# A change to a kernel

A Trainium2 kernel in Tile for eight cores. Each change is traced through the code before it is run; then its result is given, and at the end why.

## The inputs

From the reference program:

~~~python
kernel_name = 'mk_seq_postln_d1_jaxref_r8_f91312'
~~~

The reference program's inputs, by name, type and shape, before any split over the cores:

~~~text
L0_attn_X: bfloat16 [16, 512, 128]
L0_attn_Wq: bfloat16 [128, 128]
L0_attn_bq: bfloat16 [128]
L0_attn_Wk: bfloat16 [128, 128]
L0_attn_bk: bfloat16 [128]
L0_attn_Wv: bfloat16 [128, 128]
L0_attn_bv: bfloat16 [128]
L0_ffn_gate_weight: bfloat16 [8, 128]
L0_ffn_gate_bias: bfloat16 [8]
L0_ffn_up_weights: bfloat16 [8, 64, 128]
L0_ffn_down_weights: bfloat16 [8, 128, 64]
L0_ffn_shared_up_weight: bfloat16 [256, 128]
L0_ffn_shared_down_weight: bfloat16 [128, 256]
~~~

## The kernel

This version passes the check below.

~~~python
import math
import numpy as np
import ml_dtypes
import concourse.bass as bass
import concourse.tile as tile
from concourse import mybir
from concourse.libnrt import ArmIdentity, PhysicalAddress, get_dma_mask_from_physical
BF = mybir.dt.bfloat16
F32 = mybir.dt.float32
ACT = mybir.ActivationFunctionType
ALU = mybir.AluOpType
AX = mybir.AxisListType
NB = 2
S = 512
E = 128
EPS = 1e-5
def input_shard_spec():
    return {"L0_attn_X": (("core_a", "core_b", "hbm"), None, None)}
def _root_of(arm):
    chip = int(arm) // 8 * 8
    for k in range(chip, chip + 8):
        other = ArmIdentity(k, n=128)
        if other.logical % 8 == 0:
            return other.pa
    raise AssertionError
def kernel(tc, ins, outs):
    nc = tc.nc
    out = outs[0]
    X = ins["L0_attn_X"]
    ident = np.eye(E)
    center = np.eye(E) - 1.0 / E
    mask = np.where(np.arange(E)[:, None] > np.arange(E)[None, :], -1e30, 0.0)
    table = np.concatenate([ident, center, mask], axis=1).astype(ml_dtypes.bfloat16)
    table_d = nc.inline_tensor(table, name="consts_tbl")
    off = np.tile(-(np.arange(8) % 4) * 1e-30, (128, 1)).astype(np.float32)
    off_d = nc.inline_tensor(off, name="off_tbl")
    with (
        tc.tile_pool(name="const", bufs=1) as cp,
        tc.tile_pool(name="work", bufs=2) as wp,
        tc.tile_pool(name="gate", bufs=2) as gp,
        tc.tile_pool(name="psum", bufs=1, space=bass.MemoryType.PSUM) as pp,
    ):
        def ps(name, tag, bufs, shape=(128, 512), dt=F32):
            return pp.tile(list(shape), dt, name=name, tag=tag, bufs=bufs)
        x_sb = [cp.tile([128, 4, E], BF, name=f"x_sb{b}") for b in range(NB)]
        cst = cp.tile([128, 3 * E], BF, name="cst")
        wq = cp.tile([E, E], BF, name="wq")
        wk = cp.tile([E, E], BF, name="wk")
        wv = cp.tile([E, E], BF, name="wv")
        bk = cp.tile([E, 1], BF, name="bk")
        bv = cp.tile([E, 1], BF, name="bv")
        gw = cp.tile([8, E], BF, name="gw")
        gb = cp.tile([128, 8], BF, name="gb")
        offs = cp.tile([128, 8], F32, name="offs")
        up = cp.tile([128, 4, E], BF, name="up")
        dn = cp.tile([E, 8, 64], BF, name="dn")
        sup = cp.tile([128, 2, E], BF, name="sup")
        sdn = cp.tile([E, 256], BF, name="sdn")
        nc.sync.dma_start(out=x_sb[0][:], in_=X[0].rearrange("(p k) e -> p k e", k=4))
        nc.scalar.dma_start(out=cst[:], in_=table_d[:, :])
        nc.sync.dma_start(out=wq[:], in_=ins["L0_attn_Wq"][:, :])
        nc.scalar.dma_start(out=wk[:], in_=ins["L0_attn_Wk"][:, :])
        nc.sync.dma_start(out=x_sb[1][:], in_=X[1].rearrange("(p k) e -> p k e", k=4))
        nc.scalar.dma_start(out=wv[:], in_=ins["L0_attn_Wv"][:, :])
        nc.gpsimd.dma_start(out=bk[:], in_=ins["L0_attn_bk"][:].unsqueeze(1))
        nc.gpsimd.dma_start(out=bv[:], in_=ins["L0_attn_bv"][:].unsqueeze(1))
        nc.sync.dma_start(
            out=up[:],
            in_=ins["L0_ffn_up_weights"].rearrange("e i h -> (e i) h").rearrange("(p c) h -> p c h", c=4),
        )
        nc.sync.dma_start(
            out=sup[:], in_=ins["L0_ffn_shared_up_weight"].rearrange("(p c) h -> p c h", c=2)
        )
        nc.gpsimd.dma_start(out=gw[:], in_=ins["L0_ffn_gate_weight"][:, :])
        nc.gpsimd.dma_start(out=gb[:], in_=ins["L0_ffn_gate_bias"][:].partition_broadcast(128))
        nc.gpsimd.dma_start(out=offs[:], in_=off_d[:, :])
        nc.sync.dma_start(out=dn[:], in_=ins["L0_ffn_down_weights"].rearrange("e h i -> h e i"))
        nc.sync.dma_start(out=sdn[:], in_=ins["L0_ffn_shared_down_weight"][:, :])
        idn = cst[:, 0:E]
        cen = cst[:, E : 2 * E]
        msk = cst[:, 2 * E : 3 * E]
        ones1 = cp.tile([1, E], BF, name="ones1")
        onesE = cp.tile([E, 1], BF, name="onesE")
        nc.vector.memset(ones1[:], 1.0)
        nc.vector.memset(onesE[:], 1.0 / E)
        powers = {}
        for value in (-0.5, -0.25, 0.5):
            powers[value] = cp.tile([128, 1], F32, name=f"pow{len(powers)}")
            nc.vector.memset(powers[value][:], value)
        def power(value, shape):
            ap = powers[value][:]
            while len(ap.shape) < len(shape):
                ap = ap.unsqueeze(1)
            return ap.to_broadcast(shape)
        scale = 1.0 / math.sqrt(E)
        mm = nc.tensor.matmul
        xT = [cp.tile([E, S], BF, name=f"xT{b}") for b in range(NB)]
        def transpose_x(b):
            t = ps("xtp", "tp", 2, (128, 4, E), BF)
            for k in range(4):
                nc.tensor.transpose(t[:, k, :], x_sb[b][:, k, :], idn)
            nc.vector.tensor_copy(out=xT[b][:].rearrange("e (p k) -> e k p", k=4), in_=t[:])
        aT = cp.tile([E, E], BF, name="aT")
        cb = cp.tile([E, 1], F32, name="cb")
        wvc = cp.tile([E, E], BF, name="wvc")
        bvc = cp.tile([1, 4, E], BF, name="bvc")
        upT = cp.tile([E, 6, 128], BF, name="upT")
        gT = cp.tile([E, 8], BF, name="gT")
        dnc = cp.tile([128, 6, E], BF, name="dnc")
        def prep_qk():
            t = ps("w_ps", "tp", 2)
            mm(t[:, 0:E], lhsT=wk[:], rhs=wq[:], start=True, stop=True)
            mm(t[:, E : E + 1], lhsT=wq[:], rhs=bk[:], start=True, stop=True)
            nc.vector.tensor_scalar(aT[:], t[:, 0:E], scale, None, ALU.mult)
            nc.vector.tensor_scalar(cb[:], t[:, E : E + 1], scale, None, ALU.mult)
        def prep_v():
            t = ps("w_ps", "tp", 2)
            mm(t[:, 0:E], lhsT=wv[:], rhs=cen, start=True, stop=True)
            mm(t[0:1, E : 2 * E], lhsT=bv[:], rhs=cen, start=True, stop=True)
            nc.vector.tensor_copy(out=wvc[:], in_=t[:, 0:E])
            nc.vector.tensor_copy(
                out=bvc[:], in_=t[0:1, E : 2 * E].unsqueeze(1).to_broadcast([1, 4, E])
            )
        def prep_up():
            t = ps("u_ps", "tp", 2, (128, 4, E), BF)
            for c in range(4):
                nc.tensor.transpose(t[:, c, :], up[:, c, :], idn)
            nc.scalar.copy(upT[:, 0:4, :], t[:])
            t = ps("u_ps", "tp", 2, (128, 4, E), BF)
            for c in range(2):
                nc.tensor.transpose(t[:, c, :], sup[:, c, :], idn)
            nc.tensor.transpose(t[:, 2, 0:8], gw[:], cst[0:8, 0:8])
            nc.scalar.copy(upT[:, 4:6, :], t[:, 0:2, :])
            nc.scalar.copy(gT[:], t[:, 2, 0:8])
        def prep_down():
            t = ps("d_ps", "tp", 2, (128, 4, E))
            flat = dn[:].rearrange("h e i -> h (e i)")
            for c in range(4):
                mm(t[:, c, :], lhsT=flat[:, c::4], rhs=cen, start=True, stop=True)
            nc.scalar.copy(dnc[:, 0:4, :], t[:])
            t = ps("d_ps", "tp", 2, (128, 4, E))
            for c in range(2):
                mm(t[:, c, :], lhsT=sdn[:, c::2], rhs=cen, start=True, stop=True)
            nc.scalar.copy(dnc[:, 4:6, :], t[:, 0:2, :])
        hT = [cp.tile([E, S], BF, name=f"hT{b}") for b in range(NB)]
        stat = [cp.tile([128, 4, 9], F32, name=f"stat{b}") for b in range(NB)]
        def attention(b):
            t = ps("y_ps", "mm", 5)
            mm(t[:], lhsT=aT[:], rhs=xT[b][:], start=True, stop=True)
            yT = wp.tile([E, S], BF, name="yT")
            nc.scalar.activation(yT[:], t[:], ACT.Identity, bias=cb[:])
            v = ps("v_ps", "mm", 5, (128, 4, E))
            mm(v[:].rearrange("p k e -> p (k e)"), lhsT=ones1[:], rhs=bvc[:].rearrange("p k e -> p (k e)"), start=True, stop=False, skip_group_check=True)
            for j in range(4):
                mm(v[:, j, :], lhsT=xT[b][:, j * E : (j + 1) * E], rhs=wvc[:], start=False, stop=j == 3, skip_group_check=True)
            nm = wp.tile([128, 4], F32, name="nm")
            z = wp.tile([128, 4], F32, name="z")
            P = []
            for j in range(4):
                n = S - j * E
                s = ps("s_ps", "mm", 5)
                mm(s[:, 0:n], lhsT=yT[:, j * E : (j + 1) * E], rhs=xT[b][:, j * E :], start=True, stop=False)
                mm(s[:, 0:E], lhsT=idn, rhs=msk, start=False, stop=True)
                nc.vector.tensor_reduce(nm[:, j : j + 1], s[:, 0:n], AX.X, ALU.max, negate=True)
                p = wp.tile([128, n], BF, name=f"p{j}")
                nc.scalar.activation(p[:], s[:, 0:n], ACT.Exp, bias=nm[:, j : j + 1], accum_out=z[:, j : j + 1])
                P.append(p)
            rz = wp.tile([128, 4], F32, name="rz")
            nc.vector.reciprocal(rz[:], z[:])
            vz = wp.tile([128, 4, E], BF, name="vz")
            nc.vector.tensor_tensor(vz[:], v[:], rz[:].unsqueeze(2).to_broadcast([128, 4, E]), ALU.mult)
            h = ps("h_ps", "mm", 5)
            mm(h[:], lhsT=cen, rhs=xT[b][:], start=True, stop=False)
            for j in range(4):
                mm(h[:, j * E :], lhsT=vz[:, j, :], rhs=P[j][:], start=False, stop=j == 3)
            nc.vector.tensor_copy(out=hT[b][:], in_=h[:])
            hL = wp.tile([E, S], BF, name="hL")
            nc.vector.tensor_tensor(hL[:], h[:], hT[b][:], ALU.subtract)
            sq = wp.tile([E, S], BF, name="sq")
            nc.scalar.activation(sq[:], h[:], ACT.Square)
            g = ps("g_ps", "tp", 2, (128, 4, 9))
            for k in range(4):
                mm(g[:, k, 0:8], lhsT=hT[b][:, k::4], rhs=gT[:], start=True, stop=False)
                mm(g[:, k, 0:8], lhsT=hL[:, k::4], rhs=gT[:], start=False, stop=True)
            for k in range(4):
                mm(g[:, k, 8:9], lhsT=sq[:, k::4], rhs=onesE[:], start=True, stop=True)
            nc.vector.tensor_copy(out=stat[b][:], in_=g[:])
        cw = [cp.tile([128, 4, 8], BF, name=f"cw{b}") for b in range(NB)]
        sw = [cp.tile([128, 4, 1], BF, name=f"sw{b}") for b in range(NB)]
        eps2 = [cp.tile([128, 4], F32, name=f"eps2{b}") for b in range(NB)]
        def routing(b):
            T = 4
            var = stat[b][:, :, 8]
            eng = nc.vector
            def tile_(name, *shape):
                return gp.tile([128, T, *shape], F32, name=name)
            rstd = tile_("rstd", 1)
            ve = tile_("ve", 1)
            nc.vector.tensor_scalar(ve[:, :, 0], var, EPS, None, ALU.add)
            nc.gpsimd.tensor_tensor(rstd[:], ve[:], power(-0.5, [128, T, 1]), ALU.pow)
            nc.gpsimd.tensor_tensor(sw[b][:], ve[:], power(-0.25, [128, T, 1]), ALU.pow)
            nc.vector.tensor_scalar(eps2[b][:], ve[:, :, 0], EPS, None, ALU.mult)
            l = tile_("l", 8)
            eng.tensor_tensor(l[:], stat[b][:, :, 0:8], rstd[:].to_broadcast([128, T, 8]), ALU.mult)
            ex = tile_("ex", 8)
            nc.scalar.activation(ex[:], l[:], ACT.Exp, scale=-1.0)
            eng.tensor_scalar(ex[:], ex[:], 1.0, None, ALU.add)
            sc = tile_("sc", 8)
            nc.vector.reciprocal(sc[:], ex[:])
            sfc = tile_("sfc", 8)
            eng.tensor_tensor(sfc[:], sc[:], gb[:].unsqueeze(1).to_broadcast([128, T, 8]), ALU.add)
            pr = sfc[:].rearrange("p t (g a k) -> p t g a k", g=2, a=2)
            mx = tile_("mx", 2, 2)
            mn = tile_("mn", 2, 2)
            eng.tensor_tensor(mx[:], pr[:, :, :, :, 0], pr[:, :, :, :, 1], ALU.max)
            eng.tensor_tensor(mn[:], pr[:, :, :, :, 0], pr[:, :, :, :, 1], ALU.min)
            top = tile_("top", 2, 2)
            lo = tile_("lo", 2)
            lm = tile_("lm", 2)
            eng.tensor_tensor(top[:, :, 0, :], mx[:, :, :, 0], mx[:, :, :, 1], ALU.max)
            eng.tensor_tensor(lo[:], mx[:, :, :, 0], mx[:, :, :, 1], ALU.min)
            eng.tensor_tensor(lm[:], mn[:, :, :, 0], mn[:, :, :, 1], ALU.max)
            eng.tensor_tensor(top[:, :, 1, :], lo[:], lm[:], ALU.max)
            gs = tile_("gs", 2)
            eng.tensor_tensor(gs[:], top[:, :, 0, :], top[:, :, 1, :], ALU.add)
            gm = tile_("gm", 2)
            eng.tensor_tensor(gm[:, :, 0], gs[:, :, 0], gs[:, :, 1], ALU.is_ge)
            eng.tensor_tensor(gm[:, :, 1], gs[:, :, 0], gs[:, :, 1], ALU.is_lt)
            mk = tile_("mk", 2, 4)
            eng.tensor_tensor(
                mk[:], sfc[:].rearrange("p t (g a) -> p t g a", g=2),
                gm[:].unsqueeze(3).to_broadcast([128, T, 2, 4]), ALU.mult,
            )
            mkf = mk[:].rearrange("p t g a -> p t (g a)")
            eng.tensor_tensor(mkf, mkf, offs[:].unsqueeze(1).to_broadcast([128, T, 8]), ALU.add)
            ts = tile_("ts", 2, 2)
            eng.tensor_tensor(ts[:], top[:], gm[:].unsqueeze(2).to_broadcast([128, T, 2, 2]), ALU.mult)
            t12 = tile_("t12", 2)
            eng.tensor_tensor(t12[:], ts[:, :, :, 0], ts[:, :, :, 1], ALU.add)
            th = tile_("th", 1)
            nc.vector.scalar_tensor_tensor(th[:, :, 0], t12[:, :, 0], 0.0, t12[:, :, 1], ALU.min, ALU.max)
            eng.tensor_scalar(th[:], th[:], -1e-30, None, ALU.max)
            sel = tile_("sel", 8)
            eng.tensor_tensor(sel[:], mkf, th[:].to_broadcast([128, T, 8]), ALU.is_ge)
            eng.tensor_tensor(sel[:], sel[:], sc[:], ALU.mult)
            den = tile_("den", 1)
            nc.vector.tensor_reduce(den[:, :, 0], sel[:], AX.X, ALU.add)
            nc.vector.tensor_scalar(den[:], den[:], 1e-20, None, ALU.add)
            nc.vector.reciprocal(den[:], den[:])
            eng.tensor_tensor(den[:], den[:], rstd[:], ALU.mult)
            eng.tensor_tensor(sel[:], sel[:], den[:].to_broadcast([128, T, 8]), ALU.mult)
            nc.vector.tensor_scalar(sel[:], sel[:], 2.5, None, ALU.mult)
            nc.gpsimd.tensor_tensor(cw[b][:], sel[:], power(0.5, [128, T, 8]), ALU.pow)
        o_sb = [cp.tile([128, 4, E], BF, name=f"o_sb{b}") for b in range(NB)]
        def ffn(b):
            cwr = wp.tile([128, 4, 8, 16], BF, name="cwr")
            nc.gpsimd.tensor_copy(out=cwr[:], in_=cw[b][:].unsqueeze(3).to_broadcast([128, 4, 8, 16]))
            wr = ps("wr_ps", "wgt", 1)
            for k in range(4):
                mm(
                    wr[:, k * E : (k + 1) * E],
                    lhsT=cwr[:, k].rearrange("p e i -> p (e i)"), rhs=idn, start=True, stop=True,
                )
            wrs = wp.tile([128, S], BF, name="wrs")
            nc.scalar.copy(wrs[:].rearrange("p (t k) -> p k t", k=4), wr[:].rearrange("p (k t) -> p k t", k=4))
            ws = ps("wr_ps", "wgt", 1)
            for k in range(4):
                mm(ws[:, k * E : (k + 1) * E], lhsT=sw[b][:, k, :].to_broadcast([128, 128]), rhs=idn, start=True, stop=True)
            wss = wp.tile([128, S], BF, name="wss")
            nc.scalar.copy(wss[:].rearrange("p (t k) -> p k t", k=4), ws[:].rearrange("p (k t) -> p k t", k=4))
            zc = ps("zc", "mm", 5, (128, 4, E))
            for k in range(4):
                mm(zc[:, k, :], lhsT=hT[b][:, k::4], rhs=idn, start=k == 0, stop=False, skip_group_check=True)
            for c in range(6):
                u = ps("u2_ps", "mm", 5)
                mm(u[:], lhsT=upT[:, c, :], rhs=hT[b][:], start=True, stop=True)
                q = wp.tile([128, S], BF, name="q", bufs=3)
                nc.vector.scalar_tensor_tensor(q[:], u[:], 0.0, (wrs if c < 4 else wss)[:], ALU.max, ALU.mult)
                q2 = wp.tile([128, S], BF, name="q2", bufs=3)
                nc.scalar.activation(q2[:], q[:], ACT.Square)
                for k in range(4):
                    mm(zc[:, k, :], lhsT=q2[:, k::4], rhs=dnc[:, c, :], start=False, stop=c == 5, skip_group_check=True)
            v2 = wp.tile([128, 4], F32, name="v2")
            junk = wp.tile([128, E], BF, name="junk")
            for k in range(4):
                nc.scalar.activation(junk[:], zc[:, k, :], ACT.Square, scale=1.0 / math.sqrt(E), accum_out=v2[:, k : k + 1])
            r2 = wp.tile([128, 4], F32, name="r2")
            nc.vector.tensor_tensor(r2[:], v2[:], eps2[b][:], ALU.add)
            nc.gpsimd.tensor_tensor(r2[:], r2[:], power(-0.5, [128, 4]), ALU.pow)
            nc.vector.tensor_tensor(o_sb[b][:], zc[:], r2[:].unsqueeze(2).to_broadcast([128, 4, E]), ALU.mult)
        transpose_x(0)
        prep_qk()
        prep_v()
        transpose_x(1)
        prep_up()
        prep_down()
        attention(0)
        routing(0)
        attention(1)
        ffn(0)
        routing(1)
        ffn(1)
        recv = [[cp.tile([128, 4, E], BF, name=f"recv{r}_{b}") for b in range(NB)] for r in range(8)]
        shared = [recv[r][b][:] for r in range(1, 8) for b in range(NB)]
        outv = out.rearrange("(r b) (p k) e -> r b p k e", b=NB, k=4)
        with tc.collective(replica_groups=[list(range(8))], shared_outs=shared, sems=NB) as cc:
            for arm in tc.SwitchCoreId([mybir.EngineType.Pool, mybir.EngineType.SP], n=128):
                rank = arm.logical % 8
                root = _root_of(arm)
                if rank:
                    mask_ = get_dma_mask_from_physical(arm.pa.phys, root.phys)
                    for b in range(NB):
                        cc.remote_dma(
                            recv[rank][b][:], o_sb[b][:], remote_sem=cc.sems[b],
                            pid=root.pnc, routing_id=root.rid, dma_engine_mask=mask_,
                        )
                else:
                    cc.wait_entry_barrier(synchronizes=[])
                    for b in range(NB):
                        nc.sync.dma_start(out=outv[0, b], in_=o_sb[b][:])
                    for b in range(NB):
                        total = 0
                        chip = int(arm) // 8 * 8
                        for k in range(chip, chip + 8):
                            if k != int(arm):
                                total += bin(get_dma_mask_from_physical(k, root.phys)).count("1")
                        cc.wait_inc(cc.sems[b], total, acquire=[recv[r][b][:] for r in range(1, 8)])
                        for r in range(1, 8):
                            nc.sync.dma_start(out=outv[r, b], in_=recv[r][b][:])
~~~

## The check

Each version is built for the chip and then run in the instruction-level simulator with its race detector on. The run must end, and the outputs must be finite and agree with the reference within bounds. A version can fail by a data race, a semaphore race, a deadlock, NaN or inf, wrong values, a read of memory that it has not written, or a refusal by the build. The simulator fills memory that was never written with NaN and refuses most reads of bytes that still belong to an earlier tile. Tile gives a tile its slot at its first write; tiles of one tag take their slots in the order in which the code first writes them, while other ready work may be reordered; a deadlock over slots is found when the kernel is built.

## Change 1, to the kernel above

~~~diff
--- before.py
+++ after.py
@@ -1,6 +1,4 @@
 import math
-import numpy as np
-import ml_dtypes
 import concourse.bass as bass
 import concourse.tile as tile
 from concourse import mybir
@@ -27,13 +25,6 @@
     nc = tc.nc
     out = outs[0]
     X = ins["L0_attn_X"]
-    ident = np.eye(E)
-    center = np.eye(E) - 1.0 / E
-    mask = np.where(np.arange(E)[:, None] > np.arange(E)[None, :], -1e30, 0.0)
-    table = np.concatenate([ident, center, mask], axis=1).astype(ml_dtypes.bfloat16)
-    table_d = nc.inline_tensor(table, name="consts_tbl")
-    off = np.tile(-(np.arange(8) % 4) * 1e-30, (128, 1)).astype(np.float32)
-    off_d = nc.inline_tensor(off, name="off_tbl")
     with (
         tc.tile_pool(name="const", bufs=1) as cp,
         tc.tile_pool(name="work", bufs=2) as wp,
@@ -42,8 +33,23 @@
     ):
         def ps(name, tag, bufs, shape=(128, 512), dt=F32):
             return pp.tile(list(shape), dt, name=name, tag=tag, bufs=bufs)
+        idn = cp.tile([128, E], BF, name="idn")
+        cen = cp.tile([128, E], BF, name="cen")
+        msk = cp.tile([128, E], BF, name="msk")
+        ones = cp.tile([128, S], BF, name="ones")
+        onesE = cp.tile([E, 1], BF, name="onesE")
+        offs = cp.tile([128, 8], F32, name="offs")
+        nc.vector.memset(ones[:], 1.0)
+        nc.vector.memset(cen[:], -1.0 / E)
+        nc.vector.memset(msk[:], 0.0)
+        nc.vector.memset(onesE[:], 1.0 / E)
+        half = cp.tile([128, 1], F32, name="half")
+        nc.vector.memset(half[:], -0.5)
+        for a in range(4):
+            nc.vector.memset(offs[:, a::4], -a * 1e-30)
+        act_in = cp.tile([1, 1], F32, name="act_in")
+        nc.scalar.activation(act_in[:], half[0:1, :], ACT.Exp)
         x_sb = [cp.tile([128, 4, E], BF, name=f"x_sb{b}") for b in range(NB)]
-        cst = cp.tile([128, 3 * E], BF, name="cst")
         wq = cp.tile([E, E], BF, name="wq")
         wk = cp.tile([E, E], BF, name="wk")
         wv = cp.tile([E, E], BF, name="wv")
@@ -51,19 +57,16 @@
         bv = cp.tile([E, 1], BF, name="bv")
         gw = cp.tile([8, E], BF, name="gw")
         gb = cp.tile([128, 8], BF, name="gb")
-        offs = cp.tile([128, 8], F32, name="offs")
         up = cp.tile([128, 4, E], BF, name="up")
         dn = cp.tile([E, 8, 64], BF, name="dn")
         sup = cp.tile([128, 2, E], BF, name="sup")
         sdn = cp.tile([E, 256], BF, name="sdn")
         nc.sync.dma_start(out=x_sb[0][:], in_=X[0].rearrange("(p k) e -> p k e", k=4))
-        nc.scalar.dma_start(out=cst[:], in_=table_d[:, :])
-        nc.sync.dma_start(out=wq[:], in_=ins["L0_attn_Wq"][:, :])
-        nc.scalar.dma_start(out=wk[:], in_=ins["L0_attn_Wk"][:, :])
+        nc.scalar.dma_start(out=wq[:], in_=ins["L0_attn_Wq"][:, :])
+        nc.sync.dma_start(out=wk[:], in_=ins["L0_attn_Wk"][:, :])
         nc.sync.dma_start(out=x_sb[1][:], in_=X[1].rearrange("(p k) e -> p k e", k=4))
+        nc.scalar.dma_start(out=bk[:], in_=ins["L0_attn_bk"][:].unsqueeze(1))
         nc.scalar.dma_start(out=wv[:], in_=ins["L0_attn_Wv"][:, :])
-        nc.gpsimd.dma_start(out=bk[:], in_=ins["L0_attn_bk"][:].unsqueeze(1))
-        nc.gpsimd.dma_start(out=bv[:], in_=ins["L0_attn_bv"][:].unsqueeze(1))
         nc.sync.dma_start(
             out=up[:],
             in_=ins["L0_ffn_up_weights"].rearrange("e i h -> (e i) h").rearrange("(p c) h -> p c h", c=4),
@@ -71,41 +74,42 @@
         nc.sync.dma_start(
             out=sup[:], in_=ins["L0_ffn_shared_up_weight"].rearrange("(p c) h -> p c h", c=2)
         )
+        nc.sync.dma_start(out=dn[:], in_=ins["L0_ffn_down_weights"].rearrange("e h i -> h e i"))
+        nc.sync.dma_start(out=sdn[:], in_=ins["L0_ffn_shared_down_weight"][:, :])
+        nc.gpsimd.memset(idn[:], 0.0)
+        nc.gpsimd.affine_select(
+            out=idn[:], in_=idn[:], compare_op=ALU.not_equal, fill=1.0, base=0,
+            pattern=[[-1, E]], channel_multiplier=1,
+        )
+        nc.gpsimd.dma_start(out=bv[:], in_=ins["L0_attn_bv"][:].unsqueeze(1))
         nc.gpsimd.dma_start(out=gw[:], in_=ins["L0_ffn_gate_weight"][:, :])
         nc.gpsimd.dma_start(out=gb[:], in_=ins["L0_ffn_gate_bias"][:].partition_broadcast(128))
-        nc.gpsimd.dma_start(out=offs[:], in_=off_d[:, :])
-        nc.sync.dma_start(out=dn[:], in_=ins["L0_ffn_down_weights"].rearrange("e h i -> h e i"))
-        nc.sync.dma_start(out=sdn[:], in_=ins["L0_ffn_shared_down_weight"][:, :])
-        idn = cst[:, 0:E]
-        cen = cst[:, E : 2 * E]
-        msk = cst[:, 2 * E : 3 * E]
-        ones1 = cp.tile([1, E], BF, name="ones1")
-        onesE = cp.tile([E, 1], BF, name="onesE")
-        nc.vector.memset(ones1[:], 1.0)
-        nc.vector.memset(onesE[:], 1.0 / E)
-        powers = {}
-        for value in (-0.5, -0.25, 0.5):
-            powers[value] = cp.tile([128, 1], F32, name=f"pow{len(powers)}")
-            nc.vector.memset(powers[value][:], value)
-        def power(value, shape):
-            ap = powers[value][:]
-            while len(ap.shape) < len(shape):
-                ap = ap.unsqueeze(1)
-            return ap.to_broadcast(shape)
+        nc.gpsimd.affine_select(
+            out=msk[:], in_=msk[:], compare_op=ALU.is_ge, fill=-1e30, base=0,
+            pattern=[[1, E]], channel_multiplier=-1,
+        )
+        nc.gpsimd.affine_select(
+            out=cen[:], in_=cen[:], compare_op=ALU.not_equal, fill=1.0 - 1.0 / E, base=0,
+            pattern=[[-1, E]], channel_multiplier=1,
+        )
         scale = 1.0 / math.sqrt(E)
         mm = nc.tensor.matmul
+        def warm(n):
+            t = ps("warm", "zc", 2)
+            for _ in range(n):
+                mm(t[:], lhsT=ones[:, 0:E], rhs=ones[:], start=True, stop=True)
         xT = [cp.tile([E, S], BF, name=f"xT{b}") for b in range(NB)]
         def transpose_x(b):
             t = ps("xtp", "tp", 2, (128, 4, E), BF)
             for k in range(4):
-                nc.tensor.transpose(t[:, k, :], x_sb[b][:, k, :], idn)
-            nc.vector.tensor_copy(out=xT[b][:].rearrange("e (p k) -> e k p", k=4), in_=t[:])
+                nc.tensor.transpose(t[:, k, :], x_sb[b][:, k, :], idn[:])
+            nc.scalar.copy(xT[b][:].rearrange("e (p k) -> e k p", k=4), t[:])
         aT = cp.tile([E, E], BF, name="aT")
         cb = cp.tile([E, 1], F32, name="cb")
         wvc = cp.tile([E, E], BF, name="wvc")
         bvc = cp.tile([1, 4, E], BF, name="bvc")
         upT = cp.tile([E, 6, 128], BF, name="upT")
-        gT = cp.tile([E, 8], BF, name="gT")
+        gT = cp.tile([E, 8], F32, name="gT")
         dnc = cp.tile([128, 6, E], BF, name="dnc")
         def prep_qk():
             t = ps("w_ps", "tp", 2)
@@ -115,190 +119,196 @@
             nc.vector.tensor_scalar(cb[:], t[:, E : E + 1], scale, None, ALU.mult)
         def prep_v():
             t = ps("w_ps", "tp", 2)
-            mm(t[:, 0:E], lhsT=wv[:], rhs=cen, start=True, stop=True)
-            mm(t[0:1, E : 2 * E], lhsT=bv[:], rhs=cen, start=True, stop=True)
+            mm(t[:, 0:E], lhsT=wv[:], rhs=cen[:], start=True, stop=True)
+            mm(t[0:1, E : 2 * E], lhsT=bv[:], rhs=cen[:], start=True, stop=True)
             nc.vector.tensor_copy(out=wvc[:], in_=t[:, 0:E])
             nc.vector.tensor_copy(
                 out=bvc[:], in_=t[0:1, E : 2 * E].unsqueeze(1).to_broadcast([1, 4, E])
             )
         def prep_up():
-            t = ps("u_ps", "tp", 2, (128, 4, E), BF)
+            t = ps("u_ps", "tp", 2, (128, 8, E), BF)
             for c in range(4):
-                nc.tensor.transpose(t[:, c, :], up[:, c, :], idn)
-            nc.scalar.copy(upT[:, 0:4, :], t[:])
-            t = ps("u_ps", "tp", 2, (128, 4, E), BF)
+                nc.tensor.transpose(t[:, c, :], up[:, c, :], idn[:])
             for c in range(2):
-                nc.tensor.transpose(t[:, c, :], sup[:, c, :], idn)
-            nc.tensor.transpose(t[:, 2, 0:8], gw[:], cst[0:8, 0:8])
-            nc.scalar.copy(upT[:, 4:6, :], t[:, 0:2, :])
-            nc.scalar.copy(gT[:], t[:, 2, 0:8])
+                nc.tensor.transpose(t[:, 4 + c, :], sup[:, c, :], idn[:])
+            nc.tensor.transpose(t[:, 6, 0:8], gw[:], idn[0:8, 0:8])
+            nc.scalar.copy(upT[:], t[:, 0:6, :])
+            nc.vector.tensor_copy(out=gT[:], in_=t[:, 6, 0:8])
         def prep_down():
             t = ps("d_ps", "tp", 2, (128, 4, E))
             flat = dn[:].rearrange("h e i -> h (e i)")
             for c in range(4):
-                mm(t[:, c, :], lhsT=flat[:, c::4], rhs=cen, start=True, stop=True)
+                mm(t[:, c, :], lhsT=flat[:, c::4], rhs=cen[:], start=True, stop=True)
             nc.scalar.copy(dnc[:, 0:4, :], t[:])
             t = ps("d_ps", "tp", 2, (128, 4, E))
             for c in range(2):
-                mm(t[:, c, :], lhsT=sdn[:, c::2], rhs=cen, start=True, stop=True)
+                mm(t[:, c, :], lhsT=sdn[:, c::2], rhs=cen[:], start=True, stop=True)
             nc.scalar.copy(dnc[:, 4:6, :], t[:, 0:2, :])
-        hT = [cp.tile([E, S], BF, name=f"hT{b}") for b in range(NB)]
-        stat = [cp.tile([128, 4, 9], F32, name=f"stat{b}") for b in range(NB)]
+        hT = [cp.tile([E, 4, 128], BF, name=f"hT{b}") for b in range(NB)]
+        gate_ps = [None] * NB
         def attention(b):
-            t = ps("y_ps", "mm", 5)
+            t = ps("y_ps", "mm", 4)
             mm(t[:], lhsT=aT[:], rhs=xT[b][:], start=True, stop=True)
             yT = wp.tile([E, S], BF, name="yT")
             nc.scalar.activation(yT[:], t[:], ACT.Identity, bias=cb[:])
-            v = ps("v_ps", "mm", 5, (128, 4, E))
-            mm(v[:].rearrange("p k e -> p (k e)"), lhsT=ones1[:], rhs=bvc[:].rearrange("p k e -> p (k e)"), start=True, stop=False, skip_group_check=True)
-            for j in range(4):
-                mm(v[:, j, :], lhsT=xT[b][:, j * E : (j + 1) * E], rhs=wvc[:], start=False, stop=j == 3, skip_group_check=True)
             nm = wp.tile([128, 4], F32, name="nm")
             z = wp.tile([128, 4], F32, name="z")
             P = []
             for j in range(4):
                 n = S - j * E
-                s = ps("s_ps", "mm", 5)
+                s = ps("s_ps", "mm", 4)
                 mm(s[:, 0:n], lhsT=yT[:, j * E : (j + 1) * E], rhs=xT[b][:, j * E :], start=True, stop=False)
-                mm(s[:, 0:E], lhsT=idn, rhs=msk, start=False, stop=True)
+                mm(s[:, 0:E], lhsT=idn[:], rhs=msk[:], start=False, stop=True)
                 nc.vector.tensor_reduce(nm[:, j : j + 1], s[:, 0:n], AX.X, ALU.max, negate=True)
                 p = wp.tile([128, n], BF, name=f"p{j}")
                 nc.scalar.activation(p[:], s[:, 0:n], ACT.Exp, bias=nm[:, j : j + 1], accum_out=z[:, j : j + 1])
                 P.append(p)
+            v = ps("v_ps", "mm", 4, (128, 4, E))
+            mm(v[:].rearrange("p k e -> p (k e)"), lhsT=ones[0:1, 0:E], rhs=bvc[:].rearrange("p k e -> p (k e)"), start=True, stop=False, skip_group_check=True)
+            for j in range(4):
+                mm(v[:, j, :], lhsT=xT[b][:, j * E : (j + 1) * E], rhs=wvc[:], start=False, stop=j == 3, skip_group_check=True)
             rz = wp.tile([128, 4], F32, name="rz")
             nc.vector.reciprocal(rz[:], z[:])
             vz = wp.tile([128, 4, E], BF, name="vz")
             nc.vector.tensor_tensor(vz[:], v[:], rz[:].unsqueeze(2).to_broadcast([128, 4, E]), ALU.mult)
-            h = ps("h_ps", "mm", 5)
-            mm(h[:], lhsT=cen, rhs=xT[b][:], start=True, stop=False)
+            h = ps("h_ps", "mm", 4)
+            mm(h[:], lhsT=cen[:], rhs=xT[b][:], start=True, stop=False)
             for j in range(4):
                 mm(h[:, j * E :], lhsT=vz[:, j, :], rhs=P[j][:], start=False, stop=j == 3)
-            nc.vector.tensor_copy(out=hT[b][:], in_=h[:])
-            hL = wp.tile([E, S], BF, name="hL")
-            nc.vector.tensor_tensor(hL[:], h[:], hT[b][:], ALU.subtract)
-            sq = wp.tile([E, S], BF, name="sq")
-            nc.scalar.activation(sq[:], h[:], ACT.Square)
+            hv = h[:].rearrange("e (p k) -> e k p", k=4)
+            sq = wp.tile([E, 4, 128], BF, name="sq")
+            nc.scalar.activation(sq[:], hv, ACT.Square)
+            nc.vector.tensor_copy(out=hT[b][:], in_=hv)
+            h32 = wp.tile([E, 4, 128], F32, name="h32")
+            nc.scalar.copy(h32[:], hv)
             g = ps("g_ps", "tp", 2, (128, 4, 9))
             for k in range(4):
-                mm(g[:, k, 0:8], lhsT=hT[b][:, k::4], rhs=gT[:], start=True, stop=False)
-                mm(g[:, k, 0:8], lhsT=hL[:, k::4], rhs=gT[:], start=False, stop=True)
-            for k in range(4):
-                mm(g[:, k, 8:9], lhsT=sq[:, k::4], rhs=onesE[:], start=True, stop=True)
-            nc.vector.tensor_copy(out=stat[b][:], in_=g[:])
-        cw = [cp.tile([128, 4, 8], BF, name=f"cw{b}") for b in range(NB)]
-        sw = [cp.tile([128, 4, 1], BF, name=f"sw{b}") for b in range(NB)]
+                mm(g[:, k, 8:9], lhsT=sq[:, k, :], rhs=onesE[:], start=True, stop=True)
+            for k in range(4):
+                mm(g[:, k, 0:8], lhsT=h32[:, k, :], rhs=gT[:], start=True, stop=True)
+            gate_ps[b] = g
+        hs = [cp.tile([128, 4, E], BF, name=f"hs{b}") for b in range(NB)]
         eps2 = [cp.tile([128, 4], F32, name=f"eps2{b}") for b in range(NB)]
+        cwr = [cp.tile([128, 4, 8, 16], BF, name=f"cwr{b}") for b in range(NB)]
+        selw = [cp.tile([128, 4, 9], F32, name=f"selw{b}") for b in range(NB)]
+        for b in range(NB):
+            nc.gpsimd.memset(selw[b][:, :, 8:9], 1e-20)
         def routing(b):
             T = 4
-            var = stat[b][:, :, 8]
-            eng = nc.vector
-            def tile_(name, *shape):
-                return gp.tile([128, T, *shape], F32, name=name)
+            tt = nc.vector.tensor_tensor
+            def tile_(name, *shape, dt=F32):
+                return gp.tile([128, T, *shape], dt, name=name)
+            g = gate_ps[b]
             rstd = tile_("rstd", 1)
             ve = tile_("ve", 1)
-            nc.vector.tensor_scalar(ve[:, :, 0], var, EPS, None, ALU.add)
-            nc.gpsimd.tensor_tensor(rstd[:], ve[:], power(-0.5, [128, T, 1]), ALU.pow)
-            nc.gpsimd.tensor_tensor(sw[b][:], ve[:], power(-0.25, [128, T, 1]), ALU.pow)
-            nc.vector.tensor_scalar(eps2[b][:], ve[:, :, 0], EPS, None, ALU.mult)
+            std = tile_("std", 1, dt=BF)
+            nc.vector.tensor_scalar(ve[:], g[:, :, 8:9], EPS, None, ALU.add)
+            nc.gpsimd.tensor_tensor(rstd[:], ve[:], half[:].unsqueeze(1).to_broadcast([128, T, 1]), ALU.pow)
+            nc.gpsimd.tensor_tensor(std[:], ve[:], rstd[:], ALU.mult)
+            nc.gpsimd.tensor_tensor(eps2[b][:], ve[:, :, 0], ve[:, :, 0], ALU.mult)
+            nc.gpsimd.tensor_scalar(eps2[b][:], eps2[b][:], EPS, None, ALU.mult)
+            ws = ps("ws_ps", "tp", 2, (128, 4, E))
+            for k in range(4):
+                mm(ws[:, k, :], lhsT=std[:, k, :].to_broadcast([128, 128]), rhs=idn[:], start=True, stop=True)
+            tt(hs[b][:], hT[b][:], ws[:], ALU.mult)
             l = tile_("l", 8)
-            eng.tensor_tensor(l[:], stat[b][:, :, 0:8], rstd[:].to_broadcast([128, T, 8]), ALU.mult)
+            tt(l[:], g[:, :, 0:8], rstd[:].to_broadcast([128, T, 8]), ALU.mult)
             ex = tile_("ex", 8)
             nc.scalar.activation(ex[:], l[:], ACT.Exp, scale=-1.0)
-            eng.tensor_scalar(ex[:], ex[:], 1.0, None, ALU.add)
+            nc.vector.tensor_scalar(ex[:], ex[:], 1.0, None, ALU.add)
             sc = tile_("sc", 8)
             nc.vector.reciprocal(sc[:], ex[:])
             sfc = tile_("sfc", 8)
-            eng.tensor_tensor(sfc[:], sc[:], gb[:].unsqueeze(1).to_broadcast([128, T, 8]), ALU.add)
+            tt(sfc[:], sc[:], gb[:].unsqueeze(1).to_broadcast([128, T, 8]), ALU.add)
             pr = sfc[:].rearrange("p t (g a k) -> p t g a k", g=2, a=2)
-            mx = tile_("mx", 2, 2)
-            mn = tile_("mn", 2, 2)
-            eng.tensor_tensor(mx[:], pr[:, :, :, :, 0], pr[:, :, :, :, 1], ALU.max)
-            eng.tensor_tensor(mn[:], pr[:, :, :, :, 0], pr[:, :, :, :, 1], ALU.min)
-            top = tile_("top", 2, 2)
-            lo = tile_("lo", 2)
-            lm = tile_("lm", 2)
-            eng.tensor_tensor(top[:, :, 0, :], mx[:, :, :, 0], mx[:, :, :, 1], ALU.max)
-            eng.tensor_tensor(lo[:], mx[:, :, :, 0], mx[:, :, :, 1], ALU.min)
-            eng.tensor_tensor(lm[:], mn[:, :, :, 0], mn[:, :, :, 1], ALU.max)
-            eng.tensor_tensor(top[:, :, 1, :], lo[:], lm[:], ALU.max)
+            pm = tile_("pm", 2, 2)
+            pa = tile_("pa", 2, 2)
+            tt(pm[:], pr[:, :, :, :, 0], pr[:, :, :, :, 1], ALU.max)
+            tt(pa[:], pr[:, :, :, :, 0], pr[:, :, :, :, 1], ALU.add)
             gs = tile_("gs", 2)
-            eng.tensor_tensor(gs[:], top[:, :, 0, :], top[:, :, 1, :], ALU.add)
-            gm = tile_("gm", 2)
-            eng.tensor_tensor(gm[:, :, 0], gs[:, :, 0], gs[:, :, 1], ALU.is_ge)
-            eng.tensor_tensor(gm[:, :, 1], gs[:, :, 0], gs[:, :, 1], ALU.is_lt)
+            ms = tile_("ms", 2)
+            tt(ms[:], pm[:, :, :, 0], pm[:, :, :, 1], ALU.add)
+            tt(gs[:], pa[:, :, :, 0], pa[:, :, :, 1], ALU.max)
+            tt(gs[:], gs[:], ms[:], ALU.max)
+            d = tile_("d", 2)
+            tt(d[:, :, 0], gs[:, :, 0], gs[:, :, 1], ALU.is_ge)
+            tt(d[:, :, 1], gs[:, :, 0], gs[:, :, 1], ALU.is_lt)
             mk = tile_("mk", 2, 4)
-            eng.tensor_tensor(
-                mk[:], sfc[:].rearrange("p t (g a) -> p t g a", g=2),
-                gm[:].unsqueeze(3).to_broadcast([128, T, 2, 4]), ALU.mult,
-            )
+            tt(mk[:], sfc[:].rearrange("p t (g a) -> p t g a", g=2), d[:].unsqueeze(3).to_broadcast([128, T, 2, 4]), ALU.mult)
             mkf = mk[:].rearrange("p t g a -> p t (g a)")
-            eng.tensor_tensor(mkf, mkf, offs[:].unsqueeze(1).to_broadcast([128, T, 8]), ALU.add)
-            ts = tile_("ts", 2, 2)
-            eng.tensor_tensor(ts[:], top[:], gm[:].unsqueeze(2).to_broadcast([128, T, 2, 2]), ALU.mult)
-            t12 = tile_("t12", 2)
-            eng.tensor_tensor(t12[:], ts[:, :, :, 0], ts[:, :, :, 1], ALU.add)
-            th = tile_("th", 1)
-            nc.vector.scalar_tensor_tensor(th[:, :, 0], t12[:, :, 0], 0.0, t12[:, :, 1], ALU.min, ALU.max)
-            eng.tensor_scalar(th[:], th[:], -1e-30, None, ALU.max)
+            tt(mkf, mkf, offs[:].unsqueeze(1).to_broadcast([128, T, 8]), ALU.add)
+            top = tile_("top", 8)
+            for k in range(T):
+                nc.vector.max(out=top[:, k, :], in_=mkf[:, k, :])
             sel = tile_("sel", 8)
-            eng.tensor_tensor(sel[:], mkf, th[:].to_broadcast([128, T, 8]), ALU.is_ge)
-            eng.tensor_tensor(sel[:], sel[:], sc[:], ALU.mult)
+            tt(sel[:], mkf, top[:, :, 1:2].to_broadcast([128, T, 8]), ALU.is_ge)
+            w = selw[b]
+            tt(w[:, :, 0:8], sel[:], sc[:], ALU.mult)
             den = tile_("den", 1)
-            nc.vector.tensor_reduce(den[:, :, 0], sel[:], AX.X, ALU.add)
-            nc.vector.tensor_scalar(den[:], den[:], 1e-20, None, ALU.add)
+            nc.vector.tensor_reduce(den[:, :, 0], w[:], AX.X, ALU.add)
+            nc.vector.tensor_scalar(den[:], den[:], 0.4, None, ALU.mult)
             nc.vector.reciprocal(den[:], den[:])
-            eng.tensor_tensor(den[:], den[:], rstd[:], ALU.mult)
-            eng.tensor_tensor(sel[:], sel[:], den[:].to_broadcast([128, T, 8]), ALU.mult)
-            nc.vector.tensor_scalar(sel[:], sel[:], 2.5, None, ALU.mult)
-            nc.gpsimd.tensor_tensor(cw[b][:], sel[:], power(0.5, [128, T, 8]), ALU.pow)
+            cw = tile_("cw", 8, dt=BF)
+            tt(cw[:], w[:, :, 0:8], den[:].to_broadcast([128, T, 8]), ALU.mult)
+            nc.gpsimd.tensor_copy(out=cwr[b][:], in_=cw[:].unsqueeze(3).to_broadcast([128, 4, 8, 16]))
         o_sb = [cp.tile([128, 4, E], BF, name=f"o_sb{b}") for b in range(NB)]
+        rr = [cp.tile([128, 6, S], BF, name=f"rr{b}") for b in range(NB)]
+        def ffn_up(b):
+            for i, c in enumerate((4, 5, 0, 1, 2, 3)):
+                u = ps("u_ps", "mm", 4)
+                mm(u[:], lhsT=upT[:, c, :], rhs=hT[b][:].rearrange("e k p -> e (k p)"), start=True, stop=True)
+                if i % 2 == 0:
+                    r = wp.tile([128, 2, S], BF, name="r", bufs=3)
+                nc.scalar.activation(r[:, i % 2, :], u[:], ACT.Relu)
+                if c in (0, 1):
+                    nc.gpsimd.tensor_tensor(rr[b][:, c, :], r[:, i % 2, :], r[:, i % 2, :], ALU.mult)
+                elif i % 2:
+                    nc.vector.tensor_tensor(rr[b][:, c - 1 : c + 1, :], r[:], r[:], ALU.mult)
         def ffn(b):
-            cwr = wp.tile([128, 4, 8, 16], BF, name="cwr")
-            nc.gpsimd.tensor_copy(out=cwr[:], in_=cw[b][:].unsqueeze(3).to_broadcast([128, 4, 8, 16]))
-            wr = ps("wr_ps", "wgt", 1)
+            wr = ps("wr_ps", "tp", 2)
             for k in range(4):
                 mm(
                     wr[:, k * E : (k + 1) * E],
-                    lhsT=cwr[:, k].rearrange("p e i -> p (e i)"), rhs=idn, start=True, stop=True,
+                    lhsT=cwr[b][:, k].rearrange("p e i -> p (e i)"), rhs=idn[:], start=True, stop=True,
                 )
             wrs = wp.tile([128, S], BF, name="wrs")
-            nc.scalar.copy(wrs[:].rearrange("p (t k) -> p k t", k=4), wr[:].rearrange("p (k t) -> p k t", k=4))
-            ws = ps("wr_ps", "wgt", 1)
-            for k in range(4):
-                mm(ws[:, k * E : (k + 1) * E], lhsT=sw[b][:, k, :].to_broadcast([128, 128]), rhs=idn, start=True, stop=True)
-            wss = wp.tile([128, S], BF, name="wss")
-            nc.scalar.copy(wss[:].rearrange("p (t k) -> p k t", k=4), ws[:].rearrange("p (k t) -> p k t", k=4))
-            zc = ps("zc", "mm", 5, (128, 4, E))
-            for k in range(4):
-                mm(zc[:, k, :], lhsT=hT[b][:, k::4], rhs=idn, start=k == 0, stop=False, skip_group_check=True)
-            for c in range(6):
-                u = ps("u2_ps", "mm", 5)
-                mm(u[:], lhsT=upT[:, c, :], rhs=hT[b][:], start=True, stop=True)
-                q = wp.tile([128, S], BF, name="q", bufs=3)
-                nc.vector.scalar_tensor_tensor(q[:], u[:], 0.0, (wrs if c < 4 else wss)[:], ALU.max, ALU.mult)
-                q2 = wp.tile([128, S], BF, name="q2", bufs=3)
-                nc.scalar.activation(q2[:], q[:], ACT.Square)
+            nc.scalar.copy(wrs[:], wr[:])
+            zc = ps("zc", "zc", 2, (128, 4, E))
+            for k in range(4):
+                mm(zc[:, k, :], lhsT=hs[b][:, k, :], rhs=idn[:], start=k == 0, stop=False, skip_group_check=True)
+            for c in (4, 5):
                 for k in range(4):
-                    mm(zc[:, k, :], lhsT=q2[:, k::4], rhs=dnc[:, c, :], start=False, stop=c == 5, skip_group_check=True)
+                    mm(zc[:, k, :], lhsT=rr[b][:, c, k * E : (k + 1) * E], rhs=dnc[:, c, :], start=False, stop=False, skip_group_check=True)
+            for c in (0, 2):
+                rw = wp.tile([128, 2, S], BF, name="rw")
+                nc.vector.tensor_tensor(rw[:], rr[b][:, c : c + 2, :], wrs[:].unsqueeze(1).to_broadcast([128, 2, S]), ALU.mult)
+                for i in range(2):
+                    for k in range(4):
+                        mm(zc[:, k, :], lhsT=rw[:, i, k * E : (k + 1) * E], rhs=dnc[:, c + i, :], start=False, stop=c + i == 3, skip_group_check=True)
             v2 = wp.tile([128, 4], F32, name="v2")
             junk = wp.tile([128, E], BF, name="junk")
             for k in range(4):
                 nc.scalar.activation(junk[:], zc[:, k, :], ACT.Square, scale=1.0 / math.sqrt(E), accum_out=v2[:, k : k + 1])
             r2 = wp.tile([128, 4], F32, name="r2")
-            nc.vector.tensor_tensor(r2[:], v2[:], eps2[b][:], ALU.add)
-            nc.gpsimd.tensor_tensor(r2[:], r2[:], power(-0.5, [128, 4]), ALU.pow)
-            nc.vector.tensor_tensor(o_sb[b][:], zc[:], r2[:].unsqueeze(2).to_broadcast([128, 4, E]), ALU.mult)
+            nc.gpsimd.tensor_tensor(v2[:], v2[:], eps2[b][:], ALU.add)
+            nc.gpsimd.tensor_tensor(r2[:], v2[:], half[:].to_broadcast([128, 4]), ALU.pow)
+            nc.vector.tensor_tensor(o_sb[b][:, 0:2], zc[:, 0:2], r2[:, 0:2].unsqueeze(2).to_broadcast([128, 2, E]), ALU.mult)
+            for k in (2, 3):
+                nc.scalar.activation(o_sb[b][:, k], zc[:, k], ACT.Copy, scale=r2[:, k : k + 1])
+        warm(9)
         transpose_x(0)
         prep_qk()
+        transpose_x(1)
         prep_v()
-        transpose_x(1)
         prep_up()
-        prep_down()
         attention(0)
         routing(0)
         attention(1)
+        prep_down()
+        ffn_up(0)
         ffn(0)
         routing(1)
+        ffn_up(1)
         ffn(1)
         recv = [[cp.tile([128, 4, E], BF, name=f"recv{r}_{b}") for b in range(NB)] for r in range(8)]
         shared = [recv[r][b][:] for r in range(1, 8) for b in range(NB)]
~~~

### Trace

1. Hunks, in the diff's order.
   - Imports and inline tables go. `idn`, `cen`, `msk`, `offs` become SBUF tiles built by memset and `affine_select`.
   - `half`, `ones` and `act_in` are new. The DMAs for `wq`, `wk`, `bk` and `bv` change queue or place.
   - `warm(n)` uses PSUM tag `zc`, 2 slots. `transpose_x` evacuates on ScalarE.
   - `gT` becomes F32, and `prep_up` uses one (128, 8, E) BF tile.
   - `attention`: tag `mm` goes from 5 to 4, `v` comes after the scores, `hT` is [E,4,128], `h32` replaces `hL`, and `g` stays in PSUM through `gate_ps`.
   - `routing`: `std`, `ws`, `hs`, `selw`, `vector.max`, `cwr`. `ffn_up` is new, `ffn` is rewritten, and the call order changes.

2. Does a removed name survive? `np`, `ml_dtypes`, `cst`, `powers`, `ones1`, `stat`, `sw` and `hL` have no remaining use: `idn[0:8, 0:8]` replaces the `cst` slice, `half` replaces `power`, and `ones[0:1, 0:E]` replaces `ones1`. Each new tile is written before its first read in code order, `half` included, whose memset precedes the `act_in` activation.

3. Do the generated constants equal the table? Taking the condition as keeping the input and its failure as writing `fill`: `idn` tests p - j != 0, so zeros stay and the diagonal gets 1. `cen` keeps -1/128 and puts 0.9921875 on the diagonal, exact in bf16. `msk` tests j - p >= 0, so p > j gets -1e30, which is the old `np.where`. The Trainium skill does not give the sign convention; all three uses agree with this reading. `offs[:, a::4]` covers columns a and a+4 with -a·1e-30, as `arange(8) % 4` did.

4. PSUM space: `zc` 2 + `tp` 2 + `mm` 4 = 8 banks. The widest new tile, (128, 8, E) BF, is 8·128·2 = 2048 bytes, exactly one bank. The six transposes and the [128, 8] gate block at index 6 fit, start on 4-byte boundaries and have even lengths, so the Trainium skill's pairwise rule for 2-byte transposes in "PSUM — Partial Sum Buffer" puts every element at its own address.

5. Can `tp` deadlock now that `g` lives longer? The first-write order is xtp0, w, xtp1, w, u, g0, ws0, g1, d, d, wr0, ws1, wr1. At ws0, g0 holds one slot and u has been read by its copies, so ws0 takes the other. g1 needs g0 or ws0 freed: g0 ends at `tt(l[:], g[:, :, 0:8], ...)`, which needs `rstd` only; ws0 ends at the `hs` multiply. With g1 live, d, d, wr0 and ws1 pass through the other slot; each is freed by a copy or multiply that needs nothing from g1's successors. Even if a later tile had to wait for g1, g1's last read (`l` of batch 1) needs g1, its `rstd` and a second `l` slot, all available. No cycle is found.

6. `mm` with 4 slots: y, s0, s1, s2 fill them; s3 waits for the `yT` activation, then v for s0's Exp, and h for s1's. Scores no longer compete with a live `v`. `h` ends after `sq`, `hT` and `h32`. In `ffn_up` each `u` ends with its Relu. `zc`: warm, zc0, zc1; warm has no reader and ends with its ninth matmul, all full writes with `start=True`.

7. Is token order consistent? `hv` is e k p, so `hT`, `sq` and `h32` hold token 4p+k at [k, p]. `u` therefore has columns (k p), `wr[:, k*E:...]` is written in (k p), and `wrs` is a straight copy. `zc[:, k, :]` takes `k*E:(k+1)*E`. The old `k::4` and the rearranged evacuation disappear together.

8. `g` in one bank: four `start=True` matmuls write column 8, then four write columns 0:8. Each clears bits but not data, and none accumulates, so earlier columns stay. `h32` and `gT` are both F32, and `gT` is a cast of the bf16 transpose.

9. Is the scaling still that of layer norm? Formerly zc = h + relu(u)²·w·rstd, which is std times the true value, with eps·ve. Now zc = std·h + relu(u)²·w, which is std² times it, so the variance carries ve², and `eps2` is ve·ve·EPS. Shared chunks 4, 5 enter unweighted, which is right at this scale. `std` = ve·rstd is bf16, an error of a fraction of a percent on the residual term.

10. Routing. The best pair sum in a group of four is max(pa0, pa1, pm0+pm1): every pair lies inside a half or across halves. `max` over 8 values per k gives `top[:, k, :]`, and index 1 is the second largest of `mkf`. With a negative chosen group the zeros at 0 and -1e-30 win in order, as the old threshold arranged. `selw` has column 8 = 1e-20 from the GpSimd memset, and the reduce covers 9 columns; 0.4·sum inverted is 2.5/sum. The old rstd and square root are rightly absent.

11. `ffn_up`, first trip: i=0, c=4 allocates `r`; i=1, c=5 squares both into `rr[:, 4:6]`. Middle: i=2, c=0 and i=3, c=1 square single halves on GpSimd. Last: i=4, 5 square into `rr[:, 2:4]`. All six rows are written before `ffn` reads them. GpSimd operands here, and in `eps2`, `std` and `v2`, are all SBUF; `ve` is an SBUF tile that holds column 8 of `g` plus EPS.

12. `zc` accumulation: k=0 of the `hs` loop carries `start`, clearing the whole bank; k=1..3 overwrite on clear bits. Chunks 4, 5, 0, 1, 2, 3 add, and `stop` comes at c+i=3 for each k. `dnc` is written by `prep_down`, called before `ffn(0)`.

13. `o_sb` halves: VectorE writes k=0,1 and ScalarE writes k=2,3 from the same PSUM bank. Do two readers collide? The Trainium skill's PSUM page counts reads against reads as collisions; Tile's bank tracker serializes two engines on one bank of a tensor, so they are ordered. The same covers `h`, read by ScalarE and VectorE, and `u_ps`. `ACT.Copy` with a [128,1] scale fits func(scale·in + bias). The remote DMAs and the output DMAs to `outv[0, b]` depend on all three writes through `o_sb`.

14. Weighing: no certain fault was found. The riskiest new access is `gate_ps[b]` read across other `tp` tiles, closed by `tt(l[:], g[:, :, 0:8], ...)` depending only on `rstd`. Residual doubt lies in bf16 rounding of `rr`, `rw` and `std`, and in builder checks on `ACT.Copy` with a tensor scale. The forecast is that the version passes.

Verdict before the run: it passes the check (chance of passing: 84 in 100).

### Result

The version passed the check.

## Why change 1 passed

A near version read memory that it had not written, or went out of bounds:

~~~text
concourse.bass_interp.WorkerFailure: Worker process crashed during simulation: 1 (exit code 1), 2 (exit code 1), 3 (exit code 1), 4 (exit code 1), 5 (exit code 1), 6 (exit code 1), 7 (exit code 1), 8 (exit code 1)
Worker 1 raised RuntimeError: Attempt to read data for sbuf tensor gT_167 (id: 34) accessed memory that's uninitialized
(The other workers' errors are in this exception's `raised`, and on stderr.)
~~~

From that version to this one:

~~~diff
--- before.py
+++ after.py
@@ -301,6 +301,6 @@
         transpose_x(1)
         prep_v()
+        prep_up()
         attention(0)
-        prep_up()
         routing(0)
         attention(1)
~~~

The tile on which the near version failed is `gT`. Its only reader is `mm(g[:, k, 0:8], lhsT=h32[:, k, :], rhs=gT[:], start=True, stop=True)` inside `attention(b)`. Its only writer is `nc.vector.tensor_copy(out=gT[:], in_=t[:, 6, 0:8])` inside `prep_up`. The line that keeps it right is the call `prep_up()` placed before `attention(0)`.

The rule comes from the language's dependency tracking: dependencies are built from the accesses in the order in which the code makes them. A read traced before any write has no producer to wait for. The later write is then ordered after that read.

The near version calls `attention(0)` and then `prep_up()`. Its message, "Attempt to read data for sbuf tensor gT_167 ... uninitialized", names exactly this tile, and only that matmul reads it. The message does not print the instruction, but no other printed line fits. `upT`, also written by `prep_up`, would have survived the move, because it is first read in `ffn_up(0)`, after both calls. The kernel before the change also called `prep_up()` ahead of `attention(0)`, which protected its gate matmuls.

The pass is a simulator result. No run on a chip is shown.

The trace in hindsight. The forecast was right. The deciding risk was met only indirectly: step 2 vouches for new tiles, and step 8 says `gT` "is a cast of the bf16 transpose", but neither names the call order that puts that cast before the gate matmul. Step 5 lists u before g0, which is that order, used only for slots. The recount agrees: 8 banks, 2048 bytes for the widest `prep_up` tile, and two `tp` slots. The result settles, for the check, the doubts of step 14 about bf16 rounding and `ACT.Copy` with a tensor scale. Step 3's `affine_select` convention was a reading of agreement; the pass supports it.

To carry over. When a change rewrites or reorders setup helpers, check for each tile a helper fills that the helper's call precedes the first call that reads it. `gT` is needed in `attention(0)`, while `upT` from the same helper is first needed in `ffn_up(0)`.
